# Expert-tile loops: batched register loads of the per-tile row and expert tables on the load queue and TensorE, with a padded expert table

A Trainium2 kernel in raw Bass, reviewed for correctness before it was run.

## The reference

~~~python
import numpy as np
import jax
import jax.numpy as jnp
def _softmax(x, axis=-1):
    return jax.nn.softmax(x, axis=axis)
def _gelu(x):
    return jax.nn.gelu(x, approximate=True)
def _silu(x):
    return jax.nn.silu(x)
def _sigmoid(x):
    return jax.nn.sigmoid(x)
def _layernorm(x, axis=-1, eps=1e-05):
    m = jnp.mean(x, axis=axis, keepdims=True)
    v = jnp.var(x, axis=axis, keepdims=True)
    return (x - m) / jnp.sqrt(v + eps)
def _scatter_add(tgt, idx, src, axis=0):
    return tgt.at[idx].add(src)
def _segment_sum(src, seg, n):
    return jax.ops.segment_sum(src, seg, n)
kernel_name = 'mk_adaln_ffn_d2_seqx_r4_9c569e'
def setup_inputs(seed: int=0):
    np.random.seed(seed)
    _w = jnp.asarray
    def _rec_inputs():
        import jax
        import jax.numpy as jnp
        _rk = jax.random.key(seed)
        x = -7.109e-05 + 0.9999 * jax.random.normal(jax.random.fold_in(_rk, 1), (8, 256, 256), jnp.float32)
        _lenS = 256 - jax.random.randint(jax.random.fold_in(_rk, 7), (8,), 0, max(1, 256 // 4) + 1, jnp.int32)
        _lenS2 = 256 - jax.random.randint(jax.random.fold_in(_rk, 8), (8,), 0, max(1, 256 // 4) + 1, jnp.int32)
        itok_B_0_8 = jax.random.randint(jax.random.fold_in(_rk, 11), (8,), 0, 9, jnp.int32)
        itok_B_0_6 = jax.random.randint(jax.random.fold_in(_rk, 12), (8,), 0, 7, jnp.int32)
        return (x, itok_B_0_8, itok_B_0_6)
    x, itok_B_0_8, itok_B_0_6 = _rec_inputs()
    def _L0_cond_setup():
        import jax, jax.numpy as jnp
        import numpy as np
        LN_EPS = 1e-05
        key = jax.random.key(seed)
        ks = jax.random.split(key, 8)
        B, S, H, A, L = (32, 512, 256, 64, 10)
        return {'hidden_states': jax.random.normal(ks[0], (B, S, H), dtype=jnp.float32), 'language_ids': jax.random.randint(ks[1], (B,), 0, L, dtype=jnp.int64), 'W1': jax.random.normal(ks[2], (L, H, A), dtype=jnp.float32) * (1.0 / np.sqrt(H)), 'b1': jnp.zeros((L, A), dtype=jnp.float32), 'W2': jax.random.normal(ks[3], (L, A, H), dtype=jnp.float32) * (1.0 / np.sqrt(A)), 'b2': jnp.zeros((L, H), dtype=jnp.float32), 'gamma': jnp.ones((L, H), dtype=jnp.float32), 'beta': jnp.zeros((L, H), dtype=jnp.float32)}
    _L0_cond_all = _L0_cond_setup()
    _L0_cond_in = {k: v for k, v in _L0_cond_all.items() if k in ('W1', 'b1', 'W2', 'b2', 'gamma', 'beta')}
    del _L0_cond_all
    def _L0_ffn_setup():
        import jax, jax.numpy as jnp
        import numpy as np
        B, S, D_MODEL, D_HIDDEN = (4, 512, 256, 1024)
        def act_quant(x):
            scale = 127.0 / jnp.clip(jnp.max(jnp.abs(x), axis=-1, keepdims=True), 1e-05)
            return jnp.clip(jnp.round(x * scale), -128, 127) / scale
        def weight_quant(w):
            scale = 1.0 / jnp.clip(jnp.mean(jnp.abs(w)), 1e-05)
            return jnp.clip(jnp.round(w * scale), -1, 1) / scale
        def bit_linear(x, w):
            xq = x + jax.lax.stop_gradient(act_quant(x) - x)
            wq = w + jax.lax.stop_gradient(weight_quant(w) - w)
            return jnp.einsum('bsd,hd->bsh', xq, wq)
        def depthwise_conv1d(x_bcl, w, b):
            y = jax.lax.conv_general_dilated(x_bcl, w, window_strides=(1,), padding=[(1, 1)], dimension_numbers=('NCH', 'OIH', 'NCH'), feature_group_count=x_bcl.shape[1])
            return y + b[None, :, None]
        key = jax.random.key(seed)
        ks = jax.random.split(key, 5)
        lim1 = 1.0 / np.sqrt(D_MODEL)
        lim2 = 1.0 / np.sqrt(D_HIDDEN)
        limc = 1.0 / np.sqrt(3.0)
        return {'x': jax.random.normal(ks[0], (B, S, D_MODEL), dtype=jnp.float32), 'w1': jax.random.uniform(ks[1], (D_HIDDEN, D_MODEL), jnp.float32, -lim1, lim1), 'conv_w': jax.random.uniform(ks[2], (D_HIDDEN, 1, 3), jnp.float32, -limc, limc), 'conv_b': jax.random.uniform(ks[3], (D_HIDDEN,), jnp.float32, -limc, limc), 'w2': jax.random.uniform(ks[4], (D_MODEL, D_HIDDEN), jnp.float32, -lim2, lim2)}
    _L0_ffn_all = _L0_ffn_setup()
    _L0_ffn_in = {k: v for k, v in _L0_ffn_all.items() if k in ('w1', 'conv_w', 'conv_b', 'w2')}
    del _L0_ffn_all
    def _L1_cond_setup():
        import jax, jax.numpy as jnp
        import numpy as np
        N_PROFILES = 8
        HIDDEN = 256
        BOTTLENECK = 128
        EPS = 1e-05
        key = jax.random.key(seed)
        ks = jax.random.split(key, 8)
        B, S, H, K, P = (16, 512, HIDDEN, BOTTLENECK, N_PROFILES)
        down_w = jax.random.normal(ks[0], (P, H, K), dtype=jnp.float32) * (1.0 / np.sqrt(H))
        down_b = jax.random.normal(ks[1], (P, K), dtype=jnp.float32) * 0.01
        up_w = jax.random.normal(ks[2], (P, K, H), dtype=jnp.float32) * (1.0 / np.sqrt(K))
        up_b = jax.random.normal(ks[3], (P, H), dtype=jnp.float32) * 0.01
        ln_g = jnp.ones((P, H), dtype=jnp.float32)
        ln_b = jnp.zeros((P, H), dtype=jnp.float32)
        hidden = jax.random.normal(ks[4], (B, S, H), dtype=jnp.float32)
        profile_ids = jax.random.randint(ks[5], (B,), 0, P)
        return {'hidden': hidden, 'profile_ids': profile_ids, 'down_w': down_w, 'down_b': down_b, 'up_w': up_w, 'up_b': up_b, 'ln_g': ln_g, 'ln_b': ln_b}
    _L1_cond_all = _L1_cond_setup()
    _L1_cond_in = {k: v for k, v in _L1_cond_all.items() if k in ('down_w', 'down_b', 'up_w', 'up_b', 'ln_g', 'ln_b')}
    del _L1_cond_all
    def _L1_ffn_setup():
        import jax, jax.numpy as jnp
        import numpy as np
        from jax import lax
        TOP_K = 4
        N_GROUP = 4
        TOPK_GROUP = 2
        ROUTED_SCALE = 2.5
        NEG_INF = -1000000000.0
        def _route(xf, router_weight, router_bias):
            T = xf.shape[0]
            E = router_weight.shape[0]
            logits = xf @ router_weight.T
            scores = jax.nn.sigmoid(logits)
            s_choice = scores + router_bias
            per_group = E // N_GROUP
            sg = s_choice.reshape(T, N_GROUP, per_group)
            group_scores = lax.top_k(sg, 2)[0].sum(-1)
            _, gidx = lax.top_k(group_scores, TOPK_GROUP)
            gmask = jnp.zeros((T, N_GROUP), dtype=bool).at[jnp.arange(T)[:, None], gidx].set(True)
            masked = jnp.where(gmask[:, :, None], sg, NEG_INF).reshape(T, E)
            _, topk_idx = lax.top_k(masked, TOP_K)
            w = jnp.take_along_axis(scores, topk_idx, axis=1)
            w = w / (w.sum(-1, keepdims=True) + 1e-20) * ROUTED_SCALE
            combine = jnp.zeros((T, E), dtype=xf.dtype).at[jnp.arange(T)[:, None], topk_idx].add(w)
            return combine
        key = jax.random.key(seed)
        ks = jax.random.split(key, 6)
        B, S, H, I, E = (2, 512, 256, 128, 16)
        x = jax.random.normal(ks[0], (B, S, H), dtype=jnp.float32)
        router_weight = jax.random.normal(ks[1], (E, H), dtype=jnp.float32) * 0.02
        router_bias = jnp.zeros((E,), dtype=jnp.float32)
        w_gate = jax.random.normal(ks[2], (E, I, H), dtype=jnp.float32) * 0.02
        w_up = jax.random.normal(ks[3], (E, I, H), dtype=jnp.float32) * 0.02
        w_down = jax.random.normal(ks[4], (E, H, I), dtype=jnp.float32) * 0.02
        return {'x': x, 'router_weight': router_weight, 'router_bias': router_bias, 'w_gate': w_gate, 'w_up': w_up, 'w_down': w_down}
    _L1_ffn_all = _L1_ffn_setup()
    _L1_ffn_in = {k: v for k, v in _L1_ffn_all.items() if k in ('router_weight', 'router_bias', 'w_gate', 'w_up', 'w_down')}
    del _L1_ffn_all
    return {'x': x, 'itok_B_0_8': itok_B_0_8, 'itok_B_0_6': itok_B_0_6, 'L0_cond_W1': _L0_cond_in['W1'], 'L0_cond_b1': _L0_cond_in['b1'], 'L0_cond_W2': _L0_cond_in['W2'], 'L0_cond_b2': _L0_cond_in['b2'], 'L0_cond_gamma': _L0_cond_in['gamma'], 'L0_cond_beta': _L0_cond_in['beta'], 'L0_ffn_w1': _L0_ffn_in['w1'], 'L0_ffn_conv_w': _L0_ffn_in['conv_w'], 'L0_ffn_conv_b': _L0_ffn_in['conv_b'], 'L0_ffn_w2': _L0_ffn_in['w2'], 'L1_cond_down_w': _L1_cond_in['down_w'], 'L1_cond_down_b': _L1_cond_in['down_b'], 'L1_cond_up_w': _L1_cond_in['up_w'], 'L1_cond_up_b': _L1_cond_in['up_b'], 'L1_cond_ln_g': _L1_cond_in['ln_g'], 'L1_cond_ln_b': _L1_cond_in['ln_b'], 'L1_ffn_router_weight': _L1_ffn_in['router_weight'], 'L1_ffn_router_bias': _L1_ffn_in['router_bias'], 'L1_ffn_w_gate': _L1_ffn_in['w_gate'], 'L1_ffn_w_up': _L1_ffn_in['w_up'], 'L1_ffn_w_down': _L1_ffn_in['w_down']}
def reference(x, itok_B_0_8, itok_B_0_6, L0_cond_W1, L0_cond_b1, L0_cond_W2, L0_cond_b2, L0_cond_gamma, L0_cond_beta, L0_ffn_w1, L0_ffn_conv_w, L0_ffn_conv_b, L0_ffn_w2, L1_cond_down_w, L1_cond_down_b, L1_cond_up_w, L1_cond_up_b, L1_cond_ln_g, L1_cond_ln_b, L1_ffn_router_weight, L1_ffn_router_bias, L1_ffn_w_gate, L1_ffn_w_up, L1_ffn_w_down):
    import jax
    import jax.numpy as jnp
    def _L0_cond_ref(hidden_states, language_ids, W1, b1, W2, b2, gamma, beta):
        import jax, jax.numpy as jnp
        import numpy as np
        LN_EPS = 1e-05
        w1 = W1[language_ids]
        w2 = W2[language_ids]
        h = jnp.einsum('bsh,bha->bsa', hidden_states, w1) + b1[language_ids][:, None, :]
        h = jax.nn.relu(h)
        adapted = jnp.einsum('bsa,bah->bsh', h, w2) + b2[language_ids][:, None, :]
        x = hidden_states + adapted
        mean = jnp.mean(x, axis=-1, keepdims=True)
        var = jnp.mean(jnp.square(x - mean), axis=-1, keepdims=True)
        normed = (x - mean) * jax.lax.rsqrt(var + LN_EPS)
        return normed * gamma[language_ids][:, None, :] + beta[language_ids][:, None, :]
    def _L0_ffn_ref(x, w1, conv_w, conv_b, w2):
        import jax, jax.numpy as jnp
        import numpy as np
        B, S, D_MODEL, D_HIDDEN = (4, 512, 256, 1024)
        def act_quant(x):
            scale = 127.0 / jnp.clip(jnp.max(jnp.abs(x), axis=-1, keepdims=True), 1e-05)
            return jnp.clip(jnp.round(x * scale), -128, 127) / scale
        def weight_quant(w):
            scale = 1.0 / jnp.clip(jnp.mean(jnp.abs(w)), 1e-05)
            return jnp.clip(jnp.round(w * scale), -1, 1) / scale
        def bit_linear(x, w):
            xq = x + jax.lax.stop_gradient(act_quant(x) - x)
            wq = w + jax.lax.stop_gradient(weight_quant(w) - w)
            return jnp.einsum('bsd,hd->bsh', xq, wq)
        def depthwise_conv1d(x_bcl, w, b):
            y = jax.lax.conv_general_dilated(x_bcl, w, window_strides=(1,), padding=[(1, 1)], dimension_numbers=('NCH', 'OIH', 'NCH'), feature_group_count=x_bcl.shape[1])
            return y + b[None, :, None]
        h = bit_linear(x, w1)
        h = depthwise_conv1d(h.transpose(0, 2, 1), conv_w, conv_b)
        h = h.transpose(0, 2, 1)
        h = jax.nn.silu(h)
        return bit_linear(h, w2)
    def _L1_cond_ref(hidden, profile_ids, down_w, down_b, up_w, up_b, ln_g, ln_b):
        import jax, jax.numpy as jnp
        import numpy as np
        N_PROFILES = 8
        HIDDEN = 256
        BOTTLENECK = 128
        EPS = 1e-05
        Wd = down_w[profile_ids]
        bd = down_b[profile_ids][:, None]
        Wu = up_w[profile_ids]
        bu = up_b[profile_ids][:, None]
        g = ln_g[profile_ids][:, None]
        b = ln_b[profile_ids][:, None]
        z = jax.nn.relu(jnp.einsum('bsh,bhk->bsk', hidden, Wd) + bd)
        y = hidden + jnp.einsum('bsk,bkh->bsh', z, Wu) + bu
        mu = jnp.mean(y, axis=-1, keepdims=True)
        var = jnp.mean(jnp.square(y - mu), axis=-1, keepdims=True)
        return (y - mu) * jax.lax.rsqrt(var + EPS) * g + b
    def _L1_ffn_ref(x, router_weight, router_bias, w_gate, w_up, w_down):
        import jax, jax.numpy as jnp
        import numpy as np
        from jax import lax
        TOP_K = 4
        N_GROUP = 4
        TOPK_GROUP = 2
        ROUTED_SCALE = 2.5
        NEG_INF = -1000000000.0
        def _route(xf, router_weight, router_bias):
            T = xf.shape[0]
            E = router_weight.shape[0]
            logits = xf @ router_weight.T
            scores = jax.nn.sigmoid(logits)
            s_choice = scores + router_bias
            per_group = E // N_GROUP
            sg = s_choice.reshape(T, N_GROUP, per_group)
            group_scores = lax.top_k(sg, 2)[0].sum(-1)
            _, gidx = lax.top_k(group_scores, TOPK_GROUP)
            gmask = jnp.zeros((T, N_GROUP), dtype=bool).at[jnp.arange(T)[:, None], gidx].set(True)
            masked = jnp.where(gmask[:, :, None], sg, NEG_INF).reshape(T, E)
            _, topk_idx = lax.top_k(masked, TOP_K)
            w = jnp.take_along_axis(scores, topk_idx, axis=1)
            w = w / (w.sum(-1, keepdims=True) + 1e-20) * ROUTED_SCALE
            combine = jnp.zeros((T, E), dtype=xf.dtype).at[jnp.arange(T)[:, None], topk_idx].add(w)
            return combine
        B, S, H = x.shape
        E = w_gate.shape[0]
        xf = x.reshape(-1, H)
        combine = _route(xf, router_weight, router_bias)
        out = jnp.zeros_like(xf)
        for e in range(E):
            g = xf @ w_gate[e].T
            u = xf @ w_up[e].T
            y_e = jax.nn.silu(g) * u @ w_down[e].T
            out = out + combine[:, e:e + 1] * y_e
        return out.reshape(B, S, H)
    x = x + _L0_ffn_ref(_L0_cond_ref(x, itok_B_0_8, L0_cond_W1, L0_cond_b1, L0_cond_W2, L0_cond_b2, L0_cond_gamma, L0_cond_beta), L0_ffn_w1, L0_ffn_conv_w, L0_ffn_conv_b, L0_ffn_w2)
    x = x + _L1_ffn_ref(_L1_cond_ref(x, itok_B_0_6, L1_cond_down_w, L1_cond_down_b, L1_cond_up_w, L1_cond_up_b, L1_cond_ln_g, L1_cond_ln_b), L1_ffn_router_weight, L1_ffn_router_bias, L1_ffn_w_gate, L1_ffn_w_up, L1_ffn_w_down)
    return x
_drawn_inputs = setup_inputs
def setup_inputs(seed=0):
    import zlib
    import numpy as np
    out = dict(_drawn_inputs(seed))
    spreads = {'L0_cond_b1': (0.0, 0.8),
     'L0_cond_b2': (0.0, 0.8),
     'L0_cond_gamma': (1.0, 0.6),
     'L0_cond_beta': (0.0, 0.8),
     'L1_cond_ln_g': (1.0, 0.6),
     'L1_cond_ln_b': (0.0, 0.8),
     'L1_ffn_router_bias': (0.0, 0.511)}
    factors = {'L1_cond_down_w': 4.37,
     'L1_cond_down_b': 8.0,
     'L1_cond_up_w': 4.048,
     'L1_cond_up_b': 8.0,
     'L1_ffn_router_weight': 4.59,
     'L1_ffn_w_gate': 3.385,
     'L1_ffn_w_up': 3.302,
     'L1_ffn_w_down': 3.289}
    for name, (base, spread) in spreads.items():
        noise = np.random.default_rng([zlib.crc32(name.encode()), seed]).standard_normal(out[name].shape)
        drawn = base * np.exp(spread * noise) if base else spread * noise
        out[name] = jnp.asarray(drawn.astype(out[name].dtype))
    for name, factor in factors.items():
        out[name] = (out[name] * factor).astype(out[name].dtype)
    return out
~~~

## The kernel before

This version passed the check below.

Parts that the change does not touch are left out, as marked.

~~~python
from contextlib import ExitStack
import concourse.bass as bass
from concourse import mybir
ALU = mybir.AluOpType
ACT = mybir.ActivationFunctionType
AX_X = mybir.AxisListType.X
F32 = mybir.dt.float32
BF16 = mybir.dt.bfloat16
I32 = mybir.dt.int32
U32 = mybir.dt.uint32
P = 128
MAGIC = 1.5 * 2.0 ** 23
LN_EPS = 1e-5
QUANT_MIN = 1e-5
QMAX = 127.0
INV_E = 0.36787944117144233
GROUPS, GROUPS_KEPT, TOP_K = 4, 2, 4
NEG_INF = -1e9
ROUTED_SCALE = 2.5
def build(nc, x, xT, id0, id1, l0_w1, l0_b1, l0_w2b2, l0_gamma, l0_beta, w1T, conv, w2T,
          l1_down, l1_down_b, l1_up, l1_up_b, l1_gamma, l1_beta, routerT, router_bias,
          gate_upT, downT, out, sent, done):
    NB, S, D = x.shape
    TOK = NB * S
    NT = TOK // P
    TB = S // P
    DK = D // P
    A0 = l0_w1.shape[2]
    A1 = l1_down.shape[2]
    F = w1T.shape[1]
    FC = F // P
    NP = FC // 2
    E = routerT.shape[1]
    HI = downT.shape[0]
    ROW = sent.shape[1]
    REGION = TOK + P
    HT = NT // 2
    HB = NB // 2
    assert A1 == P and HI == P and TB == 2 and DK == 2
    LIVE = (TOP_K * TOK + E * (P - 1)) // P
    RING = 8
    TILES = (LIVE + RING - 1) // RING * RING
    with ExitStack() as ctx:
        def sb(name, shape, dt=F32):
            return ctx.enter_context(nc.sbuf_tensor(name, shape, dt))
        def ps(name, cols):
            return ctx.enter_context(nc.psum_tensor(name, [P, cols], F32))
        def sem(name):
            return ctx.enter_context(nc.semaphore(name))
# ... lines 50 to 111 left out
        choice = sb("choice", [P, HT, E])
        g_hi = sb("g_hi", [P, HT * GROUPS, 2])
        g_lo = sb("g_lo", [P, HT * GROUPS, 2])
        g_t = sb("g_t", [P, 3, HT * GROUPS])
        g_sum = sb("g_sum", [P, HT, GROUPS])
        g_gt = sb("g_gt", [P, HT, GROUPS, GROUPS])
        g_ge = sb("g_ge", [P, HT, GROUPS, GROUPS])
        g_first = sb("g_first", [P, HT, GROUPS, GROUPS])
        g_rank = sb("g_rank", [P, HT, GROUPS])
        g_mask = sb("g_mask", [P, HT, GROUPS])
        g_pen = sb("g_pen", [P, HT, GROUPS])
        masked = sb("masked", [P, HT, E])
        top8 = sb("top8", [P, HT, 8])
        idx8 = sb("idx8", [P, HT, 8], U32)
        idxf = sb("idxf", [P, HT, TOP_K])
        iota_e = sb("iota_e", [P, E])
        iota_region = sb("iota_region", [P, E])
        onehot = sb("onehot", [P, HT, TOP_K, E])
        picked = sb("picked", [P, HT, TOP_K, E])
        mask_b = sb("mask_b", [P, NT, E], BF16)
        wk = sb("wk", [P, HT, TOP_K])
        wsum = sb("wsum", [P, HT])
        pos = sb("pos", [P, HT, E])
        dest_f = sb("dest_f", [P, HT, TOP_K])
        dest = sb("dest", [P, NT, TOP_K], I32)
        slot_id = sb("slot_id", [P, NT, TOP_K], I32)
        rows = sb("rows", [P, HT, TOP_K, ROW])
        pad = sb("pad", [P, ROW])
        cnt = sb("cnt", [1, 4, E])
        cnt_i = sb("cnt_i", [1, E], I32)
        zrow = sb("zrow", [1, E])
        tj = sb("tj", [1, TILES])
        t_mask, t_prod = (sbuf_s[n][0:1, :, :].rearrange("a c t -> a (c t)")[:, 0:TILES * E].rearrange(
            "a (t e) -> a t e", e=E) for n in range(2))
        t_f = sb("t_f", [1, 3, TILES])
        t_exp = sb("t_exp", [1, TILES], I32)
        t_row = sb("t_row", [1, TILES], I32)
        xr = [sbuf_s[n // 4][:, 2 * (n % 4):2 * (n % 4) + 2, :].rearrange("p a b -> p (a b)")[:, 0:ROW] for n in range(RING)]
        yr = [zb[:, n // 4, (n % 4) * D:(n % 4 + 1) * D] for n in range(RING)]
        xTe = [x1T[:, :, n * P:(n + 1) * P] for n in range(2)]
        sg = [yk[:, n, 0:HI] for n in range(2)]
        he = [ya[:, n, 0:HI] for n in range(2)]
        hTe = [za[:, n, 0:HI] for n in range(2)]
        slots = [rows[:, 2 * n:2 * n + 1, :, 0:D] for n in range(4)]
        s_const = sem("s_const"); s_ident = sem("s_ident"); s_iota = sem("s_iota")
        s_w1 = sem("s_w1"); s_w2 = sem("s_w2"); s_small = sem("s_small"); s_ew = sem("s_ew")
        s_x = [sem(f"s_in{n}") for n in range(2)]
        s_p0 = [sem(f"s_p0_{n}") for n in range(2)]
        s_p1 = [sem(f"s_p1_{n}") for n in range(2)]
        s_dve = sem("s_dve")
        s_wsum = sem("s_wsum"); s_wtot = sem("s_wtot"); s_tern = sem("s_tern")
        s_hT = sem("s_hT"); s_hr = sem("s_hr"); s_ya = sem("s_ya"); s_mva = sem("s_mva")
        s_rsa = sem("s_rsa"); s_q1 = sem("s_q1"); s_za = sem("s_za"); s_rb = sem("s_rb")
        s_zaT = sem("s_zaT"); s_qT = sem("s_qT"); s_rbT = sem("s_rbT"); s_deq = sem("s_deq")
        s_h = sem("s_h"); s_g = sem("s_g"); s_c0 = sem("s_c0"); s_tap = sem("s_tap"); s_silu = sem("s_silu")
        s_sT = sem("s_sT"); s_q2 = sem("s_q2"); s_zb = sem("s_zb"); s_zbT = sem("s_zbT")
        s_q2d = sem("s_q2d"); s_q2a = sem("s_q2a"); s_y2 = sem("s_y2"); s_x1 = sem("s_x1")
        s_x1b = sem("s_x1b"); s_x1T = sem("s_x1T"); s_x1Te = sem("s_x1Te"); s_zk = sem("s_zk")
        s_zr = sem("s_zr"); s_yk = sem("s_yk"); s_mvc = sem("s_mvc"); s_rsc = sem("s_rsc")
        s_xf = sem("s_xf"); s_xfT = sem("s_xfT"); s_xfTe = sem("s_xfTe"); s_rows = sem("s_rows")
        s_lgp = sem("s_lgp"); s_lg = sem("s_lg"); s_pool = sem("s_pool")
        s_ex = sem("s_ex"); s_mask = sem("s_mask"); s_pre = sem("s_pre"); s_dest = sem("s_dest")
        s_cnt = sem("s_cnt"); s_table = sem("s_table"); s_padr = sem("s_padr")
        s_sent = [sem(f"s_sent{n}") for n in range(HT)]
        s_pad = sem("s_pad")
        s_xr = [sem(f"s_xr{n}") for n in range(RING)]
        s_back = [sem(f"s_back{n}") for n in range(RING)]
        e_xT = sem("e_xT"); e_xTc = sem("e_xTc"); e_gu = sem("e_gu"); e_sg = sem("e_sg")
        e_h = sem("e_h"); e_hT = sem("e_hT"); e_hTc = sem("e_hTc"); e_y = sem("e_y"); e_yc = sem("e_yc"); e_turn = sem("e_turn")
        s_slots = [sem(f"s_slots{n}") for n in range(4)]
        s_sum = sem("s_sum"); s_out = [sem(f"s_out{n}") for n in range(4)]
        N_P0 = 6 * 16
        N_P1 = 6 * 16
        def seq(b):
            return b // 2 + 1
        block = ctx.enter_context(nc.Block())
        ITER = range(NB + 3)
        @block.sync
        def _(sp):
            sp.dma_start(zb[:, :, :].rearrange("p a b -> p (a b)"),
                         w1T.rearrange("(k p) f -> p k f", p=P)).then_inc(s_w1, 16)
            sp.dma_start(convs[:], conv).then_inc(s_small, 16)
            sp.dma_start(sbuf_s[1][:], w2T.rearrange("(c p) d -> p c d", p=P)).then_inc(s_w2, 16)
            sp.dma_start(router[:], routerT.rearrange("(k p) e -> p k e", p=P)).then_inc(s_small, 16)
            sp.dma_start(rbias[:], router_bias.partition_broadcast(P)).then_inc(s_small, 16)
            def load_layer0(b):
                n = b % 2
                if b >= 2:
                    sp.wait_ge(s_ya, b - 1)
                    sp.wait_ge(s_q1, b - 1)
                sp.dma_start(xTb[n][:], xT[:, b * S:(b + 1) * S].rearrange("(k p) t -> p k t", p=P)).then_inc(s_x[n], 16)
                sp.dma_start(xs[:, TB * b:TB * b + TB, :], x[b].rearrange("(j p) d -> p j d", p=P)).then_inc(s_x[n], 16)
                r = sp.value_load(id0[0:1, b:b + 1], min_val=0, max_val=l0_w1.shape[0] - 1)
                one = bass.ds(r, 1)
                sp.dma_start(w1b[n][:], l0_w1[one].rearrange("a (k p) n -> p (a k) n", p=P)).then_inc(s_p0[n], 16)
                sp.dma_start(w2b[n][:], l0_w2b2[one].rearrange("a k n -> (a k) n")).then_inc(s_p0[n], 16)
# ... lines 208 to 210 left out
            def load_layer1(b):
                n = b % 2
                if b >= 2:
                    sp.wait_ge(s_yk, b - 1)
                    sp.wait_ge(s_xf, b - 1)
                    sp.wait_ge(s_x1b, b - 1)
                r = sp.value_load(id1[0:1, b:b + 1], min_val=0, max_val=l1_down.shape[0] - 1)
                one = bass.ds(r, 1)
                sp.dma_start(wdn[n][:], l1_down[one].rearrange("a (k p) n -> p (a k) n", p=P)).then_inc(s_p1[n], 16)
                sp.dma_start(wup[n][:], l1_up[one].rearrange("a k n -> (a k) n")).then_inc(s_p1[n], 16)
# ... lines 221 to 225 left out
            load_layer0(1)
            load_layer1(0)
            load_layer1(1)
            sp.dma_start(gate_up[:], gate_upT.rearrange("e (k p) n -> p e k n", p=P)).then_inc(s_ew, 16)
            sp.dma_start(down[:], downT).then_inc(s_ew, 16)
            for i in ITER:
                if 2 <= i < NB:
                    load_layer0(i)
                if 2 <= i - 3 < NB:
                    load_layer1(i - 3)
            sp.wait_ge(s_padr, 1)
            sp.dma_start(sent[E * REGION:E * REGION + P, :], pad[:]).then_inc(s_pad, 16)
            sp.wait_ge(s_cnt, 1)
            for e in range(E):
                c = sp.value_load(cnt_i[0:1, e:e + 1], min_val=0, max_val=TOK)
                sp.dma_start(sent[bass.ds(c + e * REGION, P), :], pad[:]).then_inc(s_pad, 16)
            sp.wait_ge(s_pad, 16 * (E + 1))
            for n in range(HT):
                sp.wait_ge(s_sent[n], 2 * TOP_K * 16)
            sp.wait_ge(s_table, 1)
            def load_tile(n, u, first):
                if not first:
                    sp.wait_ge(s_back[u], (n - u) * (16 // RING))
                r = sp.value_load(t_row[0:1, bass.ds(n, 1)], min_val=0, max_val=E * REGION)
                sp.dma_start(xr[u], sent[bass.ds(r, P), :]).then_inc(s_xr[u], 16)
            for u in range(RING):
                load_tile(u, u, True)
            with sp.Fori(1, TILES // RING) as i:
                for u in range(RING):
                    load_tile(i * RING + u, u, False)
            for u in range(RING):
                sp.wait_ge(s_back[u], 16 * (TILES // RING))
            for t in range(NT):
                if t >= 4:
                    sp.wait_ge(s_sum, t - 3)
                sp.dma_start(slots[t % 4], done[TOP_K * P * t:TOP_K * P * (t + 1), :].rearrange(
                    "(p a k) d -> p a k d", k=TOP_K, a=1)).then_inc(s_slots[t % 4], 16)
            for n in range(4):
                sp.wait_ge(s_out[n], 16 * (NT // 4))
        @block.gpsimd
        def _(pool):
            chain = [0]
            def link(ins):
                chain[0] += 1
                ins.then_inc(s_pool, 1)
                pool.wait_ge(s_pool, chain[0])
            pool.memset(ones[:], 1.0).then_inc(s_const, 1)
            pool.memset(gb[0][:], 0.0).then_inc(s_const, 1)
            pool.memset(gb[1][:], 0.0).then_inc(s_const, 1)
            pool.memset(hT[:], 1.0).then_inc(s_const, 1)
            pool.memset(ones_b[:], 1.0).then_inc(s_const, 1)
            pool.memset(half[:], -0.5).then_inc(s_const, 1)
            pool.memset(inv_e[:], INV_E).then_inc(s_const, 1)
            pool.memset(zrow[:], 0.0).then_inc(s_const, 1)
            link(pool.memset(ident[:], 0.0))
            pool.affine_select(out=ident[:], in_=ident[:], compare_op=ALU.not_equal, fill=1.0, base=0,
                               pattern=[[-1, P]], channel_multiplier=1).then_inc(s_ident, 1)
            link(pool.memset(before[:], 0.0))
            pool.affine_select(out=before[:], in_=before[:], compare_op=ALU.is_ge, fill=1.0, base=0,
                               pattern=[[-1, P]], channel_multiplier=1).then_inc(s_ident, 1)
            link(pool.memset(g_first[:], 0.0))
            for g in range(GROUPS):
                if g:
                    pool.memset(g_first[:, :, g, 0:g], 1.0).then_inc(s_const, 1)
            pool.iota(iota_e[:], pattern=[[1, E]], base=0, channel_multiplier=0,
                      allow_small_or_imprecise_dtypes=True).then_inc(s_iota, 1)
            pool.iota(iota_region[:], pattern=[[REGION, E]], base=0, channel_multiplier=0,
                      allow_small_or_imprecise_dtypes=True).then_inc(s_iota, 1)
            pool.iota(slot_id[:], pattern=[[P * TOP_K, NT], [1, TOP_K]], base=0,
                      channel_multiplier=TOP_K).then_inc(s_iota, 1)
            pool.iota(tj[:], pattern=[[1, TILES]], base=0, channel_multiplier=0,
                      allow_small_or_imprecise_dtypes=True).then_inc(s_iota, 1)
            link(pool.memset(pad[:], 0.0))
            pool.iota(pad[:, D:D + 1].bitcast(I32), pattern=[[0, 1]], base=TOK * TOP_K,
                      channel_multiplier=1).then_inc(s_padr, 1)
            def rstd(mv, out_, ready, b, signal):
# ... lines 302 to 304 left out
            for i in ITER:
# ... lines 306 to 321 left out
                if 0 <= b:
                    if b % HB == HB - 1:
# ... lines 324 to 329 left out
                        pool.wait_ge(s_rows, NB // 2 * (h + 1))
                        for t in range(HT):
                            for k in range(TOP_K):
                                pool.indirect_dma_start(
                                    out=sent[:, :], in_=rows[:, t, k, :], in_offset=None,
                                    out_offset=bass.IndirectOffsetOnAxis(ap=dest[:, HT * h + t, k:k + 1], axis=0),
                                ).then_inc(s_sent[t], 16)
            last_slot = pool.to_reg(TOK * TOP_K - 1)
            def give_back(n, u):
                pool.wait_ge(e_yc, n + 1)
                pool.sem_inc(e_turn, 1)
                pool.indirect_dma_start(
                    out=done[:, :], in_=yr[u], in_offset=None,
                    out_offset=bass.IndirectOffsetOnAxis(ap=xr[u][:, D:D + 1].bitcast(I32), axis=0),
                    bounds_check=last_slot, oob_is_err=False).then_inc(s_back[u], 16)
            with pool.Fori(0, TILES // RING) as i:
                for u in range(RING):
                    give_back(i * RING + u, u)
        @block.tensor
        def _(pe):
            pe.wait_ge(s_const, 8 + GROUPS - 1)
            pe.wait_ge(s_ident, 2)
            pe.wait_ge(s_wsum, 2)
            pe.matmul(p_a[:, 0:2], ones[:], wstat[:], start=True, stop=True).then_inc(s_wtot, 1)
            def adapter0_hidden(b):
                pe.wait_ge(s_x[b % 2], 32 * seq(b))
                pe.wait_ge(s_p0[b % 2], N_P0 * seq(b))
                if b:
                    pe.wait_ge(s_deq, b)
                else:
                    pe.wait_ge(s_tern, 1)
                for k in range(DK):
                    ins = pe.matmul(p_a[0:A0, 0:S], w1b[b % 2][:, k, :], xTb[b % 2][:, k, :],
                                    start=k == 0, stop=k == DK - 1)
                ins.then_inc(s_hT, 1)
            def adapter0_out(b):
                pe.wait_ge(s_hr, b + 1)
                for j in range(TB):
                    ins = pe.matmul(p_a[:, j * D:(j + 1) * D], hT[:, j * P:(j + 1) * P], w2b[b % 2][:],
                                    start=True, stop=True)
                ins.then_inc(s_ya, 1)
            def adapter0_quant(b):
# ... lines 372 to 437 left out
            def adapter1_out(b):
                pe.wait_ge(s_zr, b + 1)
                for j in range(TB):
                    ins = pe.matmul(p_c[:, j * D:(j + 1) * D], zk[:, j * P:(j + 1) * P], wup[b % 2][:],
                                    start=True, stop=True)
                ins.then_inc(s_yk, 1)
            def logits(b):
# ... lines 445 to 457 left out
            def places(h):
                pe.wait_ge(s_mask, h + 1)
                pe.matmul(p_c[:, 0:HT * E], before[:], mask_b[:, HT * h:HT * h + HT, :], start=True, stop=False,
                          skip_group_check=True)
                for t in range(HT * h):
                    pe.matmul(p_c[:, 0:HT * E], ones_b[:], mask_b[:, t:t + 1, :].to_broadcast([P, HT, E]),
                              start=False, stop=False, skip_group_check=True)
                for t in range(HT - 1):
                    n = HT - 1 - t
                    ins = pe.matmul(p_c[:, (t + 1) * E:HT * E], ones_b[:],
                                    mask_b[:, HT * h + t:HT * h + t + 1, :].to_broadcast([P, n, E]),
                                    start=False, stop=t == HT - 2, skip_group_check=True)
                if h == 1:
                    for t in range(NT):
# ... lines 472 to 507 left out
            def x_by_width(n, u):
                pe.wait_ge(s_xr[u], 16 * (n // RING + 1) if isinstance(n, int) else (n - u) * (16 // RING) + 16)
                if not (isinstance(n, int) and n < 2):
                    pe.wait_ge(e_xTc, n - 1)
                for k in range(DK):
                    ins = pe.transpose(p_pair[u % 2][:, k * P:(k + 1) * P], xr[u][:, k * P:(k + 1) * P], ident[:])
                ins.then_inc(e_xT, 1)
            def gate_and_up(n, u, e):
                pe.wait_ge(e_xTc, n + 1)
                if not (isinstance(n, int) and n < 2):
                    pe.wait_ge(e_h, n - 1)
                for k in range(DK):
                    ins = pe.matmul(p_tok[:, u % 2 * 512:u % 2 * 512 + 2 * HI], xTe[u % 2][:, k, :],
                                    gate_up[:, bass.ds(e, 1), k, :], start=k == 0, stop=k == DK - 1)
                ins.then_inc(e_gu, 1)
            def hidden_by_width(n, u):
                pe.wait_ge(e_h, n + 1)
                if not (isinstance(n, int) and n < 2):
                    pe.wait_ge(e_hTc, n - 1)
                pe.transpose((p_a, p_c)[u % 2][:, 0:P], he[u % 2], ident[:]).then_inc(e_hT, 1)
            def expert_out(n, u, e):
                pe.wait_ge(e_hTc, n + 1)
                if not (isinstance(n, int) and n < 2):
                    pe.wait_ge(e_yc, n - 1)
                pe.matmul(p_tok[:, 1024 + u % 2 * 512:1024 + u % 2 * 512 + D], hTe[u % 2],
                          down[:, bass.ds(e, 1), :], start=True, stop=True).then_inc(e_y, 1)
            def expert_of(n):
                return pe.value_load(t_exp[0:1, bass.ds(n, 1)], min_val=0, max_val=E - 1)
            def step(n, u, last=False):
                if not (last and n + 1 >= TILES):
                    x_by_width(n + 1, (u + 1) % RING)
                if not (last and n >= TILES):
                    gate_and_up(n, u, expert_of(n))
                if not (isinstance(n, int) and (n < 1 or n > TILES)):
                    hidden_by_width(n - 1, (u - 1) % RING)
                if not (isinstance(n, int) and n < 2):
                    expert_out(n - 2, (u - 2) % RING, expert_of(n - 2))
            x_by_width(0, 0)
            for n in range(RING):
                step(n, n)
            with pe.Fori(1, TILES // RING - 1) as i:
                for u in range(RING):
                    step(i * RING + u, u)
            for n in range(TILES - RING, TILES + 2):
                step(n, n % RING, last=True)
        @block.scalar
        def _(act):
            def copy(o, i_):
                return act.activation(o, i_, ACT.Copy)
            def conv_centre(b, p):
                m = NP * b + p
                act.wait_ge(s_g, m + 1)
                if m == 0:
                    act.wait_ge(s_small, 48)
                if m >= 2:
                    act.wait_ge(s_silu, m - 1)
                for c in range(2):
                    ch = 2 * p + c
                    ins = act.activation(cb[m % 2][:, c, :], gb[m % 2][:, c, 1:S + 1], ACT.Identity,
                                         bias=convs[:, ch, 3:4], scale=convs[:, ch, 1:2])
                ins.then_inc(s_c0, 1)
            def silu(m):
                b, p = m // NP, m % NP
                act.wait_ge(s_tap, m + 1)
                if p == 0 and b >= 2:
# ... lines 573 to 629 left out
            def x_copy(n, u):
                act.wait_ge(e_xT, n + 1)
                if not (isinstance(n, int) and n < 2):
                    act.wait_ge(e_gu, n - 1)
                copy(xTe[u % 2], p_pair[u % 2][:, 0:D].rearrange("p (k t) -> p k t", k=DK)).then_inc(e_xTc, 1)
            def gate(n, u):
                act.wait_ge(e_gu, n + 1)
                if not (isinstance(n, int) and n < 2):
                    act.wait_ge(e_h, n - 1)
                act.activation(sg[u % 2], p_tok[:, u % 2 * 512:u % 2 * 512 + HI], ACT.Silu).then_inc(e_sg, 1)
            x_copy(0, 0)
            for n in range(RING):
                x_copy(n + 1, (n + 1) % RING)
                gate(n, n)
            with act.Fori(1, TILES // RING - 1) as i:
                for u in range(RING):
                    x_copy(i * RING + u + 1, (u + 1) % RING)
                    gate(i * RING + u, u)
            for n in range(TILES - RING, TILES):
                if n + 1 < TILES:
                    x_copy(n + 1, (n + 1) % RING)
                gate(n, n % RING)
# ... lines 652 to 655 left out
        def _(dve):
            chain = [0]
            def mark(ins):
                chain[0] += 1
                ins.then_inc(s_dve, 1)
                return chain[0]
            def link(ins):
                dve.wait_ge(s_dve, mark(ins))
            w1f = zb[:, :, :].rearrange("p a b -> p (a b)")
            w2f = sbuf_s[1][:, :, :].rearrange("p a b -> p (a b)")
            dve.wait_ge(s_w1, 16)
            dve.tensor_reduce(wstat[:, 0:1], w1f, AX_X, ALU.add, apply_absolute_value=True).then_inc(s_wsum, 1)
            dve.wait_ge(s_w2, 16)
            dve.tensor_reduce(wstat[:, 1:2], w2f, AX_X, ALU.add, apply_absolute_value=True).then_inc(s_wsum, 1)
            dve.wait_ge(s_wtot, 1)
            link(dve.tensor_scalar(wmean[:], p_a[:, 0:2], 1.0 / (F * D), QUANT_MIN, ALU.mult, ALU.max))
# ... lines 672 to 684 left out
            def norm(y, o, mv, rs, ga, be):
# ... lines 686 to 688 left out
                for j in range(TB):
                    ins = dve.scalar_tensor_tensor(o[:, j, :], y[:, j, :], rs[:, j:j + 1], be[:], ALU.mult, ALU.add)
                return ins
            def scales(q, deq, signal):
                link(dve.tensor_scalar(q[:, 3, :], q[:, 0, :], QUANT_MIN, None, ALU.max))
                link(dve.reciprocal(q[:, 0, :], q[:, 3, :]))
                dve.tensor_scalar(q[:, 2, :], q[:, 3, :], deq, None, ALU.mult)
                dve.tensor_scalar(q[:, 1, :], q[:, 0, :], QMAX, None, ALU.mult).then_inc(signal, 1)
            def adapter0_residual(b):
                dve.wait_ge(s_ya, b + 1)
                if b:
                    dve.wait_ge(s_za, TB * b)
                link(dve.tensor_tensor(ya[:].rearrange("p j d -> p (j d)"), p_a[:, :],
                                       xs[:, TB * b:TB * b + TB, :].rearrange("p j d -> p (j d)"), ALU.add))
                stats(ya, bn_a, mv_a, s_mva)
            def adapter0_norm(b):
                dve.wait_ge(s_rsa, b + 1)
                if b:
                    dve.wait_ge(s_rb, TB * b)
                link(norm(ya, ya, mv_a, rstd_a, ga0[b % 2], be0[b % 2]))
                link(dve.tensor_reduce(q1[:, 0, :], ya[:], AX_X, ALU.max, apply_absolute_value=True))
                scales(q1, wdeq[:, 0:1], s_q1)
            def dequant_pair(m):
                b = m // NP
                dve.wait_ge(s_h, m + 1)
                if m == 0:
                    dve.wait_ge(s_const, 8 + GROUPS - 1)
                if m % NP == 0:
                    dve.wait_ge(s_deq, b + 1)
                if m >= 2:
                    dve.wait_ge(s_c0, m - 1)
                    dve.wait_ge(s_tap, m - 1)
                dve.tensor_tensor(gb[m % 2][:, :, 1:S + 1], p_pair[m % 2][:, :].rearrange("p (c t) -> p c t", c=2),
                                  deq_bc[b % 2][:].rearrange("p (a t) -> p a t", a=1).to_broadcast([P, 2, S]),
                                  ALU.mult).then_inc(s_g, 1)
            def conv_sides(m):
                dve.wait_ge(s_c0, m + 1)
                dve.wait_ge(s_g, m + 1)
                marks = []
                for c in range(2):
                    ch = 2 * (m % NP) + c
                    marks.append(mark(dve.scalar_tensor_tensor(cb[m % 2][:, c, :], gb[m % 2][:, c, 0:S], convs[:, ch, 0:1],
                                                               cb[m % 2][:, c, :], ALU.mult, ALU.add)))
                for c in range(2):
                    ch = 2 * (m % NP) + c
                    dve.wait_ge(s_dve, marks[c])
                    ins = dve.scalar_tensor_tensor(cb[m % 2][:, c, :], gb[m % 2][:, c, 2:S + 2], convs[:, ch, 2:3],
                                                   cb[m % 2][:, c, :], ALU.mult, ALU.add)
                ins.then_inc(s_tap, 1)
            def hidden_scales(b):
                dve.wait_ge(s_sT, b + 1)
                link(dve.tensor_reduce(q2[:, 0, :], p_tok[:, :].rearrange("p (j f) -> p j f", j=TB), AX_X, ALU.max,
                                       apply_absolute_value=True))
                scales(q2, wdeq[:, 1:2], s_q2)
            def route(h):
# ... lines 744 to 748 left out
                link(dve.tensor_tensor(choice[:], score[:], rbias[:].rearrange("p (a e) -> p a e", a=1).to_broadcast([P, HT, E]), ALU.add))
                four = choice[:].rearrange("p t (g a b) -> p (t g) a b", g=GROUPS, a=2)
                dve.tensor_tensor(g_hi[:], four[:, :, :, 0], four[:, :, :, 1], ALU.max)
                link(dve.tensor_tensor(g_lo[:], four[:, :, :, 0], four[:, :, :, 1], ALU.min))
# ... lines 753 to 756 left out
                link(dve.tensor_tensor(g_sum[:].rearrange("p t g -> p (t g)"), g_t[:, 0, :], g_t[:, 1, :], ALU.add))
                mine = g_sum[:].rearrange("p t (g a) -> p t g a", a=1).to_broadcast([P, HT, GROUPS, GROUPS])
                theirs = g_sum[:].rearrange("p t (a g) -> p t a g", a=1).to_broadcast([P, HT, GROUPS, GROUPS])
                dve.tensor_tensor(g_gt[:], theirs, mine, ALU.is_gt)
                link(dve.tensor_tensor(g_ge[:], theirs, mine, ALU.is_ge))
# ... lines 762 to 765 left out
                link(dve.tensor_scalar(g_pen[:], g_mask[:], -1.0, -NEG_INF, ALU.add, ALU.mult))
                per = E // GROUPS
                def wide(a):
                    return a[:].rearrange("p t (g a) -> p (t g) a", a=1).to_broadcast([P, HT * GROUPS, per])
                flat = masked[:].rearrange("p t (g a) -> p (t g) a", g=GROUPS)
                link(dve.tensor_tensor(flat, choice[:].rearrange("p t (g a) -> p (t g) a", g=GROUPS), wide(g_mask), ALU.mult))
                link(dve.tensor_tensor(flat, flat, wide(g_pen), ALU.add))
                for t in range(HT):
# ... lines 774 to 792 left out
                link(dve.scalar_tensor_tensor(rows[:, :, :, D + 1], wk[:], ROUTED_SCALE,
                                              wsum[:].rearrange("p (t a) -> p t a", a=1).to_broadcast([P, HT, TOP_K]), ALU.mult, ALU.mult))
                link(dve.tensor_copy(rows[:, :, :, D].bitcast(I32), slot_id[:, ts, :]))
                dve.wait_ge(s_pre, h + 1)
                if h == 1:
# ... lines 798 to 801 left out
                link(dve.tensor_reduce(dest_f[:], picked[:], AX_X, ALU.add))
                dve.tensor_copy(dest[:, ts, :], dest_f[:]).then_inc(s_dest, 1)
            def expert_tiles():
                link(dve.tensor_copy(cnt[:, 0, :], p_c[0:1, HT * E:HT * E + E]))
                dve.tensor_copy(cnt_i[:], cnt[:, 0, :]).then_inc(s_cnt, 1)
                link(dve.tensor_scalar(cnt[:, 1, :], cnt[:, 0, :], 1.0 / P, 0.5 - 0.5 / P, ALU.mult, ALU.add))
                link(dve.tensor_scalar(cnt[:, 1, :], cnt[:, 1, :], MAGIC, None, ALU.add))
                link(dve.tensor_scalar(cnt[:, 1, :], cnt[:, 1, :], MAGIC, None, ALU.subtract))
                dve.tensor_scalar(cnt[:, 3, :], cnt[:, 1, :], -float(P), float(REGION), ALU.mult, ALU.add)
                link(dve.tensor_tensor_scan(cnt[:, 2, :], cnt[:, 1, :], zrow[:], 0.0, ALU.add, ALU.add))
            def tile_list():
                full = [1, TILES, E]
                link(dve.tensor_tensor(t_mask, tj[:].rearrange("p (t a) -> p t a", a=1).to_broadcast(full),
                                       cnt[:, 2:3, :].to_broadcast(full), ALU.is_ge))
                link(dve.tensor_reduce(t_f[:, 0, :], t_mask, AX_X, ALU.add))
                link(dve.tensor_scalar(t_f[:, 0, :], t_f[:, 0, :], float(E - 1), None, ALU.min))
                link(dve.tensor_tensor(t_prod, t_mask, cnt[:, 3:4, :].to_broadcast(full), ALU.mult))
                link(dve.tensor_reduce(t_f[:, 1, :], t_prod, AX_X, ALU.add))
                link(dve.scalar_tensor_tensor(t_f[:, 1, :], tj[:], float(P), t_f[:, 1, :], ALU.mult, ALU.add))
                link(dve.tensor_scalar(t_f[:, 1, :], t_f[:, 1, :], float(E * REGION), None, ALU.min))
                link(dve.tensor_copy(t_exp[:], t_f[:, 0, :]))
                dve.tensor_copy(t_row[:], t_f[:, 1, :]).then_inc(s_table, 1)
            for i in ITER:
                b1, b2, b3 = i - 1, i - 2, i - 3
                for p in range(NP):
                    m = NP * b1 + p
                    if 0 <= b1 < NB:
                        dequant_pair(m)
                    if 0 <= m - 1 < NP * NB:
                        conv_sides(m - 1)
                    if p == 0:
                        if i < NB:
                            adapter0_residual(i)
                        if 0 <= b2 < NB:
                            hidden_scales(b2)
                    if p == 1:
                        if 0 <= b3:
                            dve.wait_ge(s_yk, b3 + 1)
                            if b3:
                                dve.wait_ge(s_xf, b3)
                            dve.wait_ge(s_x1b, b3 + 1)
# ... lines 843 to 878 left out
            def hidden(n, u):
                dve.wait_ge(e_sg, n + 1)
                dve.wait_ge(s_xr[u], 16 * (n // RING + 1) if isinstance(n, int) else (n - u) * (16 // RING) + 16)
                if not (isinstance(n, int) and n < 2):
                    dve.wait_ge(e_hT, n - 1)
                dve.scalar_tensor_tensor(he[u % 2], sg[u % 2], xr[u][:, D + 1:D + 2],
                                         p_tok[:, u % 2 * 512 + HI:u % 2 * 512 + 2 * HI], ALU.mult, ALU.mult).then_inc(e_h, 1)
            def hidden_copy(n, u):
                dve.wait_ge(e_hT, n + 1)
                if not (isinstance(n, int) and n < 2):
                    dve.wait_ge(e_y, n - 1)
                dve.tensor_copy(hTe[u % 2], (p_a, p_c)[u % 2][:, 0:P]).then_inc(e_hTc, 1)
            def out_copy(n, u):
                dve.wait_ge(e_y, n + 1)
                if not (isinstance(n, int) and n < RING):
                    dve.wait_ge(s_back[u], 16 * (n // RING) if isinstance(n, int) else (n - u) * (16 // RING))
                dve.tensor_copy(yr[u], p_tok[:, 1024 + u % 2 * 512:1024 + u % 2 * 512 + D]).then_inc(e_yc, 1)
            def step(n, u):
                if not (isinstance(n, int) and n >= TILES):
                    hidden(n, u)
                if not (isinstance(n, int) and (n < 1 or n > TILES)):
                    hidden_copy(n - 1, (u - 1) % RING)
                if not (isinstance(n, int) and n < 2):
                    out_copy(n - 2, (u - 2) % RING)
            for n in range(2 * RING):
                step(n, n % RING)
            with dve.Fori(2, TILES // RING) as i:
                for u in range(RING):
                    step(i * RING + u, u)
            for n in range(TILES, TILES + 2):
                step(n, n % RING)
            for t in range(NT):
                dve.wait_ge(s_slots[t % 4], 16 * (t // 4 + 1))
# ... lines 912 to 915 left out
def kernel(**inputs):
# ... lines 917 to 921 left out
    F, D = i["L0_ffn_w1"].shape
    conv = _np.concatenate([i["L0_ffn_conv_w"][:, 0, :], i["L0_ffn_conv_b"][:, None]], axis=1)
    E = i["L1_ffn_w_gate"].shape[0]
    NB, S, _ = i["x"].shape
# ... lines 926 to 949 left out
    arrays = {f"in_{k}": _np.ascontiguousarray(v) for k, v in arrays.items()}
    nc = _bacc.Bacc("TRN2", target_bir_lowering=False, num_devices=1)
    f32 = _mybir.dt.float32
    args = [nc.dram_tensor(k, v.shape, _mybir.dt.from_np(v.dtype), kind="ExternalInput").ap() for k, v in arrays.items()]
    args.append(nc.dram_tensor("out_0", i["x"].shape, f32, kind="ExternalOutput").ap())
    args.append(nc.dram_tensor("sent", (E * (NB * S + 128) + 128, D + 2), f32, kind="Internal").ap())
    args.append(nc.dram_tensor("done", (4 * NB * S, D), f32, kind="Internal").ap())
    build(nc, *args)
    r = _run(nc, [arrays], core_ids=[0])
    return r.results[0]["out_0"]
~~~

## The change

The expert phase reads a row start per tile on the sync engine and an expert number twice per tile on TensorE, one register load at a time. The change loads a whole ring of eight tiles at once through a `registers` helper, so the load latency is paid once per trip instead of once or more per tile. TensorE needs the experts of tiles n and n-2 in one step, so `t_exp` gets two zero entries in front and each trip loads ten consecutive entries: `e[u + 2]` serves tile n and `e[u]` serves tile n-2. The constant count that TensorE and VectorE wait for grows by the one new memset.

~~~diff
--- before.py
+++ after.py
@@ -143,9 +143,9 @@
         tj = sb("tj", [1, TILES])
         t_mask, t_prod = (sbuf_s[n][0:1, :, :].rearrange("a c t -> a (c t)")[:, 0:TILES * E].rearrange(
             "a (t e) -> a t e", e=E) for n in range(2))
         t_f = sb("t_f", [1, 3, TILES])
-        t_exp = sb("t_exp", [1, TILES], I32)
+        t_exp = sb("t_exp", [1, 2 + TILES], I32)
         t_row = sb("t_row", [1, TILES], I32)
         xr = [sbuf_s[n // 4][:, 2 * (n % 4):2 * (n % 4) + 2, :].rearrange("p a b -> p (a b)")[:, 0:ROW] for n in range(RING)]
         yr = [zb[:, n // 4, (n % 4) * D:(n % 4 + 1) * D] for n in range(RING)]
         xTe = [x1T[:, :, n * P:(n + 1) * P] for n in range(2)]
@@ -181,10 +181,14 @@
         s_slots = [sem(f"s_slots{n}") for n in range(4)]
         s_sum = sem("s_sum"); s_out = [sem(f"s_out{n}") for n in range(4)]
         N_P0 = 6 * 16
         N_P1 = 6 * 16
+        N_CONST = 9 + GROUPS - 1
         def seq(b):
             return b // 2 + 1
+        def registers(eng, table, first, count, most):
+            return nc.values_load_multi_w_load_instructions(
+                table[0:1, bass.ds(first, count)], engines=(eng.engine,), min_val=0, max_val=most)[1]
         block = ctx.enter_context(nc.Block())
         ITER = range(NB + 3)
         @block.sync
         def _(sp):
@@ -242,18 +246,16 @@
             sp.wait_ge(s_pad, 16 * (E + 1))
             for n in range(HT):
                 sp.wait_ge(s_sent[n], 2 * TOP_K * 16)
             sp.wait_ge(s_table, 1)
-            def load_tile(n, u, first):
-                if not first:
-                    sp.wait_ge(s_back[u], (n - u) * (16 // RING))
-                r = sp.value_load(t_row[0:1, bass.ds(n, 1)], min_val=0, max_val=E * REGION)
-                sp.dma_start(xr[u], sent[bass.ds(r, P), :]).then_inc(s_xr[u], 16)
-            for u in range(RING):
-                load_tile(u, u, True)
+            def load_tile(u, row):
+                sp.dma_start(xr[u], sent[bass.ds(row, P), :]).then_inc(s_xr[u], 16)
+            for u, row in enumerate(registers(sp, t_row, 0, RING, E * REGION)):
+                load_tile(u, row)
             with sp.Fori(1, TILES // RING) as i:
-                for u in range(RING):
-                    load_tile(i * RING + u, u, False)
+                for u, row in enumerate(registers(sp, t_row, i * RING, RING, E * REGION)):
+                    sp.wait_ge(s_back[u], i * 16)
+                    load_tile(u, row)
             for u in range(RING):
                 sp.wait_ge(s_back[u], 16 * (TILES // RING))
             for t in range(NT):
                 if t >= 4:
@@ -276,8 +278,9 @@
             pool.memset(ones_b[:], 1.0).then_inc(s_const, 1)
             pool.memset(half[:], -0.5).then_inc(s_const, 1)
             pool.memset(inv_e[:], INV_E).then_inc(s_const, 1)
             pool.memset(zrow[:], 0.0).then_inc(s_const, 1)
+            pool.memset(t_exp[:], 0).then_inc(s_const, 1)
             link(pool.memset(ident[:], 0.0))
             pool.affine_select(out=ident[:], in_=ident[:], compare_op=ALU.not_equal, fill=1.0, base=0,
                                pattern=[[-1, P]], channel_multiplier=1).then_inc(s_ident, 1)
             link(pool.memset(before[:], 0.0))
@@ -346,9 +349,9 @@
                 for u in range(RING):
                     give_back(i * RING + u, u)
         @block.tensor
         def _(pe):
-            pe.wait_ge(s_const, 8 + GROUPS - 1)
+            pe.wait_ge(s_const, N_CONST)
             pe.wait_ge(s_ident, 2)
             pe.wait_ge(s_wsum, 2)
             pe.matmul(p_a[:, 0:2], ones[:], wstat[:], start=True, stop=True).then_inc(s_wtot, 1)
             def adapter0_hidden(b):
@@ -530,27 +533,30 @@
                 if not (isinstance(n, int) and n < 2):
                     pe.wait_ge(e_yc, n - 1)
                 pe.matmul(p_tok[:, 1024 + u % 2 * 512:1024 + u % 2 * 512 + D], hTe[u % 2],
                           down[:, bass.ds(e, 1), :], start=True, stop=True).then_inc(e_y, 1)
-            def expert_of(n):
-                return pe.value_load(t_exp[0:1, bass.ds(n, 1)], min_val=0, max_val=E - 1)
-            def step(n, u, last=False):
+            def step(n, u, e, last=False):
                 if not (last and n + 1 >= TILES):
                     x_by_width(n + 1, (u + 1) % RING)
                 if not (last and n >= TILES):
-                    gate_and_up(n, u, expert_of(n))
+                    gate_and_up(n, u, e[u + 2])
                 if not (isinstance(n, int) and (n < 1 or n > TILES)):
                     hidden_by_width(n - 1, (u - 1) % RING)
                 if not (isinstance(n, int) and n < 2):
-                    expert_out(n - 2, (u - 2) % RING, expert_of(n - 2))
+                    expert_out(n - 2, (u - 2) % RING, e[u])
             x_by_width(0, 0)
+            e = registers(pe, t_exp, 0, RING + 2, E - 1)
             for n in range(RING):
-                step(n, n)
+                step(n, n, e)
             with pe.Fori(1, TILES // RING - 1) as i:
+                e = registers(pe, t_exp, i * RING, RING + 2, E - 1)
                 for u in range(RING):
-                    step(i * RING + u, u)
-            for n in range(TILES - RING, TILES + 2):
-                step(n, n % RING, last=True)
+                    step(i * RING + u, u, e)
+            e = registers(pe, t_exp, TILES - RING, RING + 2, E - 1)
+            for n in range(TILES - RING, TILES):
+                step(n, n % RING, e, last=True)
+            for u in range(2):
+                step(TILES + u, u, e[RING:], last=True)
         @block.scalar
         def _(act):
             def copy(o, i_):
                 return act.activation(o, i_, ACT.Copy)
@@ -711,9 +717,9 @@
             def dequant_pair(m):
                 b = m // NP
                 dve.wait_ge(s_h, m + 1)
                 if m == 0:
-                    dve.wait_ge(s_const, 8 + GROUPS - 1)
+                    dve.wait_ge(s_const, N_CONST)
                 if m % NP == 0:
                     dve.wait_ge(s_deq, b + 1)
                 if m >= 2:
                     dve.wait_ge(s_c0, m - 1)
@@ -818,9 +824,9 @@
                 link(dve.tensor_tensor(t_prod, t_mask, cnt[:, 3:4, :].to_broadcast(full), ALU.mult))
                 link(dve.tensor_reduce(t_f[:, 1, :], t_prod, AX_X, ALU.add))
                 link(dve.scalar_tensor_tensor(t_f[:, 1, :], tj[:], float(P), t_f[:, 1, :], ALU.mult, ALU.add))
                 link(dve.tensor_scalar(t_f[:, 1, :], t_f[:, 1, :], float(E * REGION), None, ALU.min))
-                link(dve.tensor_copy(t_exp[:], t_f[:, 0, :]))
+                link(dve.tensor_copy(t_exp[:, 2:], t_f[:, 0, :]))
                 dve.tensor_copy(t_row[:], t_f[:, 1, :]).then_inc(s_table, 1)
             for i in ITER:
                 b1, b2, b3 = i - 1, i - 2, i - 3
                 for p in range(NP):
~~~

## The check

The check is the build for the chip, then a run in the instruction-level simulator with its race detector on. The run must end, and the outputs must be finite and agree with the reference within bounds. The ways it can end:

A. it passes
B. a data race: two accesses to the same memory (SBUF, PSUM or DRAM) that nothing orders, a PSUM bank conflict among them
C. a semaphore race: a wait that different increments can meet, or an increment or clear that is not ordered with a wait and can change what the wait sees
D. deadlock or hang: instructions wait on each other for ever, whether the build finds the cycle, the simulator stops, or the run times out
E. NaN or inf turns up in an output or on the way
F. wrong values: finite, but they differ from the reference by more than the check allows
G. a read of memory that was never written or still holds another tile's data, or an access out of bounds
H. the build refuses the kernel: no space, an operand or instruction that the hardware rules do not allow, or a check of the builder such as low-precision accumulation
I. the chip stops the program with an error

## The review, before the run

Sizes first. TOK is 2048, E is 16 and TOP_K is 4, so LIVE = (8192 + 2032) // 128 = 79. TILES is therefore 80, there are 10 ring trips, and `t_exp` has 82 entries.

**Expert index shift.** DVE writes `t_exp[:, 2:]`, so entry 2+n belongs to tile n.
- Prologue: base 0 loads entries 0..9. Gate for tile n uses `e[n+2]`, which is correct. `expert_out(n - 2)` uses `e[n]`, which is entry n and so tile n-2. Entries 0 and 1 are loaded but never used, because `expert_out` is skipped for n < 2.
- Loop: `pe.Fori(1, 9)` gives i = 1..8. The base is 8i, and the largest load covers 64..73, below 82.
- Tail: base 72 loads 72..81, exactly to the end. For n = 72..79, `n % RING` is 0..7, so the offsets match.
- Drain: `step(TILES + u, u, e[RING:], last=True)` reads `e[8]` and `e[9]`, entries 80 and 81, which are tiles 78 and 79. The gate branch is skipped before `e[u + 2]` is evaluated, so the short slice is never overrun.

**Uninitialised read.** Entries 0 and 1 are covered by `pool.memset(t_exp[:], 0)`. Without it the first batched load would read unwritten memory.

**Order on `t_exp`.** There are three parties.
- GpSimd's memset against DVE's write: DVE passes `dve.wait_ge(s_const, N_CONST)` in `dequant_pair(0)`, long before `tile_list`.
- GpSimd's memset against TensorE's read: TensorE's first instruction is `pe.wait_ge(s_const, N_CONST)`.
- DVE's write against TensorE's read: the first `registers(pe, ...)` follows `x_by_width(0, 0)`, which waits for `s_xr[0]` >= 16. That DMA is issued after `sp.wait_ge(s_table, 1)`. The `t_exp` copy is linked before the `t_row` copy that raises `s_table`. The old loads relied on the same chain or a stronger one.

Nothing writes the table afterwards, and it has its own allocation.

**Constant count.** There are eight old memsets, one new one, and GROUPS-1 = 3 for `g_first`, which makes 12. N_CONST = 9 + 3 = 12, and one engine raises all of them. The new memset stands after `zrow`, so an unshown wait for a count up to 8 keeps its meaning. An unshown wait still written as 11 would no longer cover the last `g_first` memset; both shown uses were converted.

**Row table on the sync queue.** The trip loads `t_row[8i .. 8i+7]`, i = 1..9, ending at 80, the table's size. The wait is now `i * 16`; the old expression was `(n - u) * (16 // RING)` = 8i * 2, the same number. It still precedes the DMA that overwrites `xr[u]`. Hoisting the row loads above those waits is harmless, because the table is fixed by then.

**Buffers and PSUM.** No matmul, transpose or copy moves relative to its waits. The `e_xT`, `e_xTc`, `e_gu`, `e_h`, `e_hT`, `e_hTc`, `e_y` and `e_yc` counts are untouched, so bank reuse in `p_pair`, `p_tok`, `p_a` and `p_c` is as before.

**Dtypes and bounds.** The table remains I32. Values are capped at 15 and at 34816, matching the `max_val` passed. No floating-point arithmetic changes.

**Space.** `t_exp` grows by 8 bytes in its row plus any padding. The skill's SBUF page puts usable space near 208 KiB per partition. The visible large tensors (`rows` about 32 KiB, `gate_up` 32 KiB, `xs` and `down` 16 KiB each) do not by themselves suggest an overflow at that margin, but part of the allocation is not shown.

**Least trusted place.** It is the helper call `values_load_multi_w_load_instructions(...)[1]`. It must return its values second, as its name suggests, and accept a dynamic slice of ten elements. It also keeps ten registers live on TensorE through an unrolled eight-step body, beside the loop index and the wait expressions. The sync queue keeps eight. A limit on registers or on the load count would stop the build; the shown code contains no sign of either.

Chances: A 82, B 3, C 2, D 2, E 1, F 2, G 2, H 5, I 1.

Forecast: A.

## The result

The version passed the check.

## Which parts matter

Each of these was run through the same check:

- the change without its part at lines 280 to 350 (from `link(pool.memset(ident[:], 0.0))`) of the kernel before: deadlocked ("DeadlockException: Deadlock detected! / simulate(): machine quiescent with 42 timeline(s) still parked — deadlock: /   core 0 I-1217: parked on SemWait { wait: SyncWait { sync_type: semaphore, id: 120, ant_name: Some("s_mva"), wait_mode: sem_ge_imm, wait_value: Some(2), wait_reg: None }, receive_overhead_ns: 35 }")
- the change without its part at lines 715 to 822 (from `dve.wait_ge(s_const, 8 + GROUPS - 1)`) of the kernel before: was refused by the build ("AssertionError: tensor_copy free size mismatch: AP[0] has 82 elements per partition, AP[1] has 80 elements per partition /   line 963, in kernel: build(nc, *args) /   line 661, in build: @block.vector")

## Why

The change keeps the kernel correct in the check because the padded table, the constant count and the trip offsets were all moved together. Two runs with a part left out show what two of those pieces carry.

**Constant count.** The shown increments of `s_const` are nine memsets and three for `g_first`, and `N_CONST = 9 + GROUPS - 1` is 12. All of them stand at the top of GpSimd's program, before its `for i in ITER:` loop. The run without `pool.memset(t_exp[:], 0).then_inc(s_const, 1)` also had TensorE's wait back at 11, so TensorE could start. VectorE still waited for 12.

In VectorE's code, trip i = 0 runs `adapter0_residual(0)`, whose `stats` call takes `s_mva`. Trip i = 1 with p = 0 runs `dequant_pair(0)`, which holds the `s_const` wait. Only after it does the same trip reach `adapter0_residual(1)`. VectorE is therefore held at a twelfth increment that never comes, and the residual of block 1 never runs.

The tool reports a waiter parked on `s_mva` with `wait_value: Some(2)`, which fits exactly that point. The value 2, not 1, also fits TensorE having passed its own constant wait. The message does not name the waiter's engine, and the bodies of `stats` and `rstd` are left out.

**Table width.** The table is `[1, 2 + TILES]`, 82 entries, and the source `t_f[:, 0, :]` has 80. The run that kept `t_exp[:]` as destination was refused: "AP[0] has 82 elements per partition, AP[1] has 80 elements per partition". The slice `t_exp[:, 2:]` makes the counts equal and puts tile n at entry n + 2.

**Offsets.** A load at base `i * RING` makes `e[u + 2]` tile 8i + u and `e[u]` tile 8i + u - 2, as `gate_and_up` and `expert_out` need. The last load covers entries 72 to 81. The drain passes `e[RING:]`, so its two steps read entries 80 and 81, tiles 78 and 79. Passing `e` there would have given them the experts of tiles 70 and 71, with no shape error to reveal it (not run).

**Order on the table.** VectorE's write follows the memset through `dve.wait_ge(s_const, N_CONST)`. TensorE's first load follows `x_by_width(0, 0)`, whose wait on `s_xr[0]` needs a DMA issued after `sp.wait_ge(s_table, 1)`. The `t_exp` copy is linked before the copy that raises `s_table`.

**Ring reuse.** The new `sp.wait_ge(s_back[u], i * 16)` equals the old `(n - u) * (16 // RING)`, which is 8i * 2. It still stands before the DMA into `xr[u]`. Moving the row loads ahead of it is harmless, since `t_row` is no longer written.

**Not settled.** Neither run reached a read of unwritten entries: one stopped before the expert phase, the other at the build. What a load of entries 0 and 1 would do without the memset, with the counts adjusted, is not run. VectorE's wait left at 11 alone is not run either. The helper's body is not printed; the pass shows only that its results were usable here.

## On a chip

No run on a chip is shown, so neither the gain from batching the loads nor their behaviour on silicon is settled. The reuse of `xr[u]` does not rest on simulator timing: the Trainium skill's DMA page says that only the full count of 16 means the data has landed, and the code waits for whole multiples of 16 on one `s_back` semaphore per ring slot.

## The review in hindsight

The review forecast A and was right. The deciding step was the constant count: eight old memsets, one new one and three for `g_first`, against "N_CONST = 9 + 3 = 12". The run without the memset confirms that the twelfth increment is needed.

The index work was the other deciding step. It followed entry 2+n through the prologue, the loop, the tail and the `e[RING:]` slice, and found no load past entry 81.

One line was narrower than the evidence. On the memset it says "Without it the first batched load would read unwritten memory." That describes the data, but as the change stands the memset is also an increment. Leaving it out with `N_CONST` still at 12 on VectorE deadlocks long before that load. The review's own count of 12 would have shown it.

The helper call was named as the place of least trust and left open, with 5 for a build refusal. That was a fair reserve, since its body is not printed; the pass closed it.

## What to carry to other kernels

When a change adds an initialising write that raises a shared semaphore, count all increments again and compare them with every wait: one increment too few held VectorE for ever, and the report named a different semaphore further on. When a table gains padding, check that each copy that filled the old table now writes a slice of the source's size, at the entries that the readers index; here the build refused 82 elements against 80, but it would not see a slice of the right size at the wrong offset. A run with an initialisation left out says nothing about uninitialised reads if it stops earlier for another reason.
